# A change to a kernel

A Trainium2 kernel in raw Bass. Each change is traced through the code before it is run; then its result is given, and at the end why.

## The inputs

From the reference program:

~~~python
kernel_name = 'mk_seq_preln_d1_jaxref_r8_c5e590'
~~~

The reference program's inputs, by name, type and shape:

~~~text
L0_attn_x: float32 [8, 256, 256]
L0_attn_wq: float32 [256, 16, 128]
L0_attn_wk: float32 [256, 16, 128]
L0_attn_wv: float32 [256, 16, 128]
L0_attn_wo: float32 [16, 128, 256]
L0_ffn_gate_w: float32 [8, 256]
L0_ffn_w1: float32 [8, 256, 176]
L0_ffn_w3: float32 [8, 256, 176]
L0_ffn_w2: float32 [8, 176, 256]
L0_ffn_sw1: float32 [256, 352]
L0_ffn_sw3: float32 [256, 352]
L0_ffn_sw2: float32 [352, 256]
~~~

## The kernel

This version passes the check below. Parts that the changes do not touch are left out, as marked.

~~~python
from contextlib import ExitStack
import itertools
import numpy as np
import concourse.bass as bass
from concourse import mybir
F32 = mybir.dt.float32
F32R = mybir.dt.float32r
I32 = mybir.dt.int32
ALU = mybir.AluOpType
ACT = mybir.ActivationFunctionType
AX = mybir.AxisListType
P = 128
B, S, D = 8, 256, 256
N, H = 16, 128
DC = D // P
ST = S // P
G, GH = 4, 4
GW = GH * H
NT = B * ST
E, I = 8, 176
SI = 2 * I
UW = 2 * I
EPS = 1e-5
MASKED = -1e30
SCALE = float(H) ** -0.5
# ... lines 26 to 31 left out
GE = 3 * DC * GW
# ... lines 33 to 36 left out
TOP = 2
# ... lines 38 to 43 left out
NF = (TOP * SEQS * S - E * (P - 1) + P - 1) // P
# ... lines 45 to 49 left out
ESLOTS, NEAR = 12, 4
# ... lines 51 to 55 left out
def build(nc, x, wq, wk, wv, wo, gate_w, w1, w3, w2, sw1, sw3, sw2, cos_t, sin_t, mask_t, ident_t,
          order_t, base_t, own_t, route_t, plan_t, zero_t, out):
    ctx = ExitStack()
    with ctx:
        def sb(name, shape, dt=F32):
            return ctx.enter_context(nc.sbuf_tensor(name, shape, dt))
        def sem(name):
            return ctx.enter_context(nc.semaphore(name))
        resid = sb("resid", [P, NT, D])
        stage = sb("stage", [P, NSTAGE, CH])
        whl = [sb(f"w_{b}", [P, G * GE + N * D], F32R) for b in ("hi", "lo")]
        ident = sb("ident", [P, P])
        xn = sb("xn", [P, ST, D])
        xnt_all = [sb(f"xnt_{b}", [P, DC * S], F32R) for b in ("hi", "lo")]
        work = sb("work", [P, 2816])
        vbuf = [[sb(f"v_{b}{a}", [P, GW], F32R) for b in ("hi", "lo")] for a in range(2)]
        v_late = [sb(f"v_late{a}", [P, GW]) for a in range(2)]
# ... lines 73 to 95 left out
        pick = sb("pick", [P, TOP, ST * E])
        member = sb("member", [P, ST * E], F32R)
        prod = sb("prod", [P, 2, TOP, ST * E])
        red = sb("red", [P, 2, TOP, ST])
        slot = sb("slot", [P, TOP, ST], I32)
        own = sb("own", [P, ST])
# ... lines 102 to 110 stand in the diff
        def wos(b):
            return whl[b][:, G * GE:].rearrange("p (n d) -> p n d", n=N)
        xnt = [t[:, :].rearrange("p (c s) -> p c s", c=DC) for t in xnt_all]
        rope_cos = work[:, 0:1024].rearrange("p (a c s) -> p a c s", a=2, c=2)
        rope_sin = work[:, 1024:2048].rearrange("p (a c s) -> p a c s", a=2, c=2)
        roped = rope_cos
        prob = [work[:, 2048 + 384 * a:2432 + 384 * a] for a in range(2)]
        US = 2 * DC * UW
        ups_s = [whl[0][:, b * US:(b + 1) * US].rearrange("p (u c m) -> p u c m", u=2, c=DC) for b in range(2)]
        d0 = 2 * US
        DE = 4 * D
        downs_e = whl[0][:, d0:d0 + E * DE].rearrange("p (e k m) -> p e k m", e=E, k=2)
        UE = 2 * DC * UW
        ups_e = [whl[1][:, 0:E * UE].rearrange("p (e b c m) -> p b e c m", e=E, b=2, c=DC)[:, b] for b in range(2)]
        ends = (d0 + E * DE, E * UE)
        downs_s = [whl[b][:, ends[b]:ends[b] + SB * D].rearrange("p (n d) -> p n d", n=SB) for b in range(2)]
        assert max(ends) + SB * D <= G * GE
        back = [whl[1][:, t * TOP * D:(t + 1) * TOP * D].bitcast(F32) for t in range(NT)]
        assert NT * TOP * D <= E * UE
        above, later, sooner = (xn[:, :, :].rearrange("p t d -> p (t d)")[:, a * ST * E * E:(a + 1) * ST * E * E].rearrange(
            "p (t i j) -> p t i j", t=ST, i=E) for a in range(3))
        th = xn[:, 1, D // 2:D // 2 + NT]
        wtop = xn[:, 1, D // 2 + NT:D // 2 + 3 * NT].rearrange("p (c t) -> p c t", c=TOP)
        before, behind = (route[:, a * E * E:(a + 1) * E * E].rearrange("p (i j) -> p i j", i=E) for a in range(2))
# ... lines 135 to 143 left out
        act_s = [[t[:, 0:SB * P].rearrange("p (k m) -> p k m", k=SB) for t in two] for two in vbuf]
        acts_e = work[:, 2048:2048 + 4 * P].rearrange("p (a m) -> p a m", a=2)
        far = G * GE
        assert (ESLOTS - NEAR) * RW <= N * D
        x_slot = [stage_all[:, n * RW:(n + 1) * RW] for n in range(NEAR)]
        x_slot += [whl[1][:, far + n * RW:far + (n + 1) * RW].bitcast(F32) for n in range(ESLOTS - NEAR)]
# ... lines 150 to 160 left out
        plan_room = (xn[:, :, :].rearrange("p t d -> p (t d)"), work[:, 1024:1728])
        xs_d = nc.dram_tensor("rows_by_expert", (XROWS, RW), F32, kind="Internal").ap()
        res_d = nc.dram_tensor("results_by_token", (PAIRS + E * (S + P), D), F32, kind="Internal").ap()
        w_d = nc.dram_tensor("weights_split", (2, P, G * GE), F32, kind="Internal").ap()
        xt_d = nc.dram_tensor("rows_transposed", (B, P, ST * D), F32, kind="Internal").ap()
        bank = [ctx.enter_context(nc.psum_tensor(f"bank{a}", [P, 512], F32)) for a in range(8)]
        def cut(a, inner):
            return bank[a][:, :].rearrange("p (a b) -> p a b", b=inner)
        p_qk = [cut(0, S), cut(1, S)]
        p_v = bank[2]
# ... lines 171 to 175 left out
        p_gate = [bank[a][:, 0:ST * E].rearrange("p (t e) -> p t e", t=ST) for a in (4, 3, 7)]
        p_rank = [bank[a][:, 0:ST * E] for a in (3, 4, 7)]
        p_total = [bank[a][:, ST * E:ST * E + E] for a in (3, 4, 7)]
        def p_us(t, u):
            return bank[((0, 1), (2, 3), (4, 5))[t][u] if t < S1 else 1 - u]
        p_ue = [bank[0], bank[1]]
        p_as = [cut(2, P), cut(3, P)]
        p_yy = [bank[4], bank[5]]
# ... lines 184 to 198 left out
        kept = [sem(f"kept{a}") for a in range(2)]
        ups_in = sem("ups_in")
        downs_in = sem("downs_in")
        experts_in = sem("experts_in")
        stats_done = sem("stats_done")
        mv_done = sem("mv_done")
# ... lines 205 to 210 stand in the diff
        resid_done = sem("resid_done")
        v_ps = sem("v_ps")
        v_hi = sem("v_hi")
        v_lo = sem("v_lo")
        qk_ps = sem("qk_ps")
        rope_mul = sem("rope_mul")
# ... lines 217 to 284 left out
        came = [sem(f"came{a}") for a in range(NT)]
        fin_first = sem("fin_first")
        fin_done = sem("fin_done")
        fin_last = sem("fin_last")
        stored = sem("stored")
        pieces = []
# ... lines 291 to 297 stand in the diff
            for who in range(2):
# ... lines 299 to 344 stand in the diff
            pair = len(kept_at) % 2
            parts = [stage[:, RAW + 2 * pair + b, :].bitcast(F32R)[:, 0:width] for b in range(2)]
            add_piece(loads, [(lambda t: t[:, 0:width], parts[0], parts[1])])
            kept_at.append([(stage[0:r, RAW + 2 * pair + b, at:at + n], w_d[a, q:q + r, to:to + n])
                            for b, at, n, r, a, q, to in places])
        for u in range(2):
# ... lines 351 to 353 left out
        for n in range(0, SB, 2):
            loads, places = [], []
            for k in range(min(2, SB - n)):
                r = min(P, SI - (n + k) * P)
                loads.append((lambda t, r=r, k=k: t[0:r, k * D:(k + 1) * D], sw2[(n + k) * P:(n + k) * P + r, :]))
                places += [(b, k * D, D, r, b, 0, ends[b] + (n + k) * D) for b in range(2)]
            add_kept(loads, len(loads) * D, places)
        for e in range(E):
# ... lines 362 to 365 left out
            loads, places = [], []
            for k, r in ((0, P), (1, E_TAIL)):
                loads.append((lambda t, r=r, k=k: t[0:r, k * D:(k + 1) * D], w2[e][k * P:k * P + r, :]))
                places += [(b, k * D, D, r, 0, 0, d0 + e * DE + (2 * k + b) * D) for b in range(2)]
            places.append((0, D, D, E_TAIL, 0, 64, d0 + e * DE + 2 * D))
            add_kept(loads, 2 * D, places)
# ... lines 372 to 379 left out
        for n, (loads, _) in enumerate(pieces):
            total[slot_of(n)] += 16 * len(loads)
            staged_count.append(total[slot_of(n)])
        FIRST, LAST = 0, B - 1
        def split_schedule():
            heads = [(FIRST, h) for h in range(10) for _ in range(2)]
            heads += [(b, h) for b in range(1, LAST) for h in (0, 2, 4, 8, 10)]
            assert len(heads) == NP - EARLY
            plan = {}
            for n, where in enumerate(heads, EARLY):
                plan.setdefault(where, []).append(n)
# ... lines 391 to 397 left out
        def rope_sum(eng, h):
            a = h % 2
            eng.tensor_tensor(roped[:, a], rope_cos[:, a], rope_sin[:, a], ALU.add).then_inc(rope_add, 1)
        block = ctx.enter_context(nc.Block())
        @block.sync
        def _(sp):
            x_t = x.rearrange("b (t p) d -> p (b t) d", p=P)
            sp.dma_start(resid[:, 0:ST, :], x_t[:, 0:ST, :]).then_inc(x_in, 16)
            sp.dma_start(ident[:, :], ident_t).then_inc(ident_in, 16)
            def rows_in(t):
# ... lines 408 to 410 left out
                src = xt_d[t // ST][:, t % ST * D:(t % ST + 1) * D].rearrange("p (c s) -> p c s", c=DC)
                sp.dma_start(xs_slot[t % XSLOTS], src).then_inc(xs_in[t % XSLOTS], 16)
            cleared_parts = []
            def clear(k, half):
# ... lines 415 to 419 left out
                cleared_parts.append((k, half))
            def piece_in(n):
# ... lines 422 to 424 left out
                for view, src in pieces[n][0]:
                    sp.dma_start(view(stage[:, slot_of(n), :]), src).then_inc(staged[slot_of(n)], 16)
            for n in range(NATT):
                piece_in(n)
                if n == 2:
                    for dst, src in ((cosn, cos_t), (sinn, sin_t)):
                        sp.dma_start(dst[:, :], src).then_inc(tables_in, 16)
# ... lines 432 to 446 left out
            for lo, hi, part in ((E_TAIL, 64, 2), (E_TAIL, P, 3), (64 + E_TAIL, P, 2)):
                there = w_d[0, lo:hi, d0:d0 + E * DE].rearrange("p (e m) -> p e m", e=E)[:, :, part * D:(part + 1) * D]
                sp.dma_start(there, zero_t[0:(hi - lo) * E, 0:D].rearrange("(p e) d -> p e d", e=E)).then_inc(blank, 16)
            def keep(k):
                sp.wait_ge(w_lo[1], lo_count(NATT + k + 1, 1))
                for part, there in kept_at[k]:
                    sp.dma_start(there, part).then_inc(kept[k % 2], 16)
# ... lines 454 to 468 left out
            def free(g):
                sp.wait_ge(qk_ps, LAST * N + (g + 1) * GH)
                sp.wait_ge(v_ps, LAST * 2 * G + 2 * (g + 1))
            def part_in(a, lo, hi, done):
                sp.dma_start(whl[a][:, lo:hi].bitcast(F32), w_d[a, :, lo:hi]).then_inc(done, 16)
# ... lines 474 to 476 left out
            def tile_in(j):
# ... lines 478 to 481 left out
                at = first_tiles[0:1, 1, j:j + 1] if j < NF else late_tiles[0:1, 1, j - NF:j - NF + 1]
                row = nc.values_load(at, engines=(mybir.EngineType.SP,), min_val=0,
                                     max_val=XROWS - P, skip_runtime_bounds_check_because="a tile of the list")
                sp.dma_start(x_slot[j % ESLOTS], xs_d[bass.ds(row, P), :]).then_inc(x_got[j % ESLOTS], 16)
            for g in range(G):
# ... lines 487 to 491 left out
                if g == G - 1:
                    sp.wait_ge(rope_mul, B * N)
# ... lines 494 to 522 left out
            def result_in(t):
                src = res_d[t * TOP * P:(t + 1) * TOP * P, :].rearrange("(p c) d -> p (c d)", c=TOP)
                sp.dma_start(back[t], src).then_inc(came[t], 16)
# ... lines 526 to 543 left out
        def _(pe):
            def three(out, lhs, rhs, start, stop, more=False):
                for n, (a, b) in enumerate(((1, 0), (0, 0), (0, 1))):
                    mm = pe.matmul(out, lhs[a], rhs[b], start=start and n == 0, stop=stop and n == 2,
                                   skip_group_check=more)
                return mm
            def transpose_xn(b):
                pe.wait_ge(xn_done, b + 1)
                for c in range(DC):
                    for t in range(ST):
# ... lines 554 to 569 stand in the diff
            def scores(j):
                h, a = j % N, j % 2
                if j < WHOLE:
                    pe.wait_ge(rope_add, j + 1)
                else:
                    pe.wait_ge(qkt_lo, j + 1 - WHOLE)
                pe.matmul(p_s[a][:, 0, 0:P], roped[:, a, 0, 0:P], roped[:, a, 1, 0:P], start=True, stop=True)
                if j < WHOLE:
                    mm = pe.matmul(p_s[a][:, 1, :], roped[:, a, 0, P:2 * P], roped[:, a, 1, :], start=True, stop=True)
                else:
                    mm = three(p_s[a][:, 1, :], [qkt[a][b][:, 0, P:2 * P] for b in range(2)],
                               [qkt[a][b][:, 1, :] for b in range(2)], True, True)
                mm.then_inc(s_ps, 1)
            def transpose_probs(h):
                for k in range(3):
                    mm = pe.transpose(p_t[:, k, :], prob[h % 2][:, k * P:(k + 1) * P], ident[:, :])
                mm.then_inc(pt_ps, 1)
            def attend(h):
                g, cols = h // GH % 2, slice(h % GH * H, (h % GH + 1) * H)
                three(p_o[:, h % 2, :], [vbuf[g][b][:, cols] for b in range(2)],
# ... lines 590 to 592 left out
            def output(h):
                for t in range(ST):
                    mm = three(p_y[:, t, :], [att[h % 2][b][:, t * P:(t + 1) * P] for b in range(2)],
                               [wos(b)[:, h, :] for b in range(2)], h == 0 and t == 0,
                               h == N - 1 and t == ST - 1, more=True)
                mm.then_inc(y_ps, 1)
            def sequence(b):
                j0 = b * N
                soon = int(b is LAST)
                for h in range(12 if b is LAST else N):
                    pe.wait_ge(prob_done, j0 + h + 1)
                    transpose_probs(h)
                    if b is not LAST or h + 2 < N:
                        if b is not FIRST:
                            if h + soon == 6:
                                pe.wait_ge(xt2_cp, b)
                            if h + soon == 7:
                                pe.wait_ge(logit_done, b)
                            if h + soon == 12:
                                pe.wait_ge(place_done, 2 * b)
                        scores(j0 + h + 2)
# ... lines 614 to 621 stand in the diff
                        if b is LAST and unit < 2:
                            return
                        if h % 4 == 0:
# ... lines 625 to 632 stand in the diff
                        pe.wait_ge(rope_mul, j0 + 15)
                        transpose_xn(b + 1)
                    if b is not FIRST and h + soon in (4, 5):
                        pe.wait_ge(max_done[1], j0 + h + 3)
                        if h + soon == 4:
                            turn_rows(b, soon)
# ... lines 639 to 641 left out
                    if h % GH == 0:
                        pe.wait_ge(v_lo, b * 4 + h // GH + 1)
                        pe.wait_ge(v_hi, b * 8 + 2 * (h // GH) + 2)
                    attend(h)
                    if b is not FIRST and h + soon == 10:
                        pe.wait_ge(max_done[1], j0 + h + 3)
                        ranks(b, soon)
                    if h >= 1 or b is not FIRST:
                        pe.wait_ge(o_lo, j0 + h)
# ... lines 651 to 657 stand in the diff
                def probs(h):
                    pe.wait_ge(prob_done, j0 + h + 1)
                    transpose_probs(h)
                def attended(h):
                    pe.wait_ge(pt_lo, j0 + h + 1)
                    attend(h)
                def finished(h):
                    pe.wait_ge(o_lo, j0 + h + 1)
                    output(h)
# ... lines 667 to 669 left out
                pe.wait_ge(v_lo, B * G)
                pe.wait_ge(v_hi, B * 2 * G)
# ... lines 672 to 689 left out
            def turn_rows(n, a):
                pe.wait_ge(xn2_done, n)
                for t in range(ST):
                    for c in range(DC):
                        mm = pe.transpose(p_turn[a][:, t * DC + c, :], xn2[:, t, c * P:(c + 1) * P], ident[:, :])
                mm.then_inc(xt2_ps, 1)
            def gate_scores(n, a):
                pe.wait_ge(xt2_cp, n)
                for t in range(ST):
                    for c in range(DC):
                        mm = pe.matmul(p_gate[a][:, t, :], xt2[:, t * DC + c, :], gate_t[:, c, :], start=c == 0,
                                       stop=c == DC - 1)
                mm.then_inc(gate_ps, 1)
            def ranks(n, a):
                pe.wait_ge(routed, (n - 1) * RP + 4)
                pe.wait_ge(logit_done, n)
                first, second = member[:, 0:E], member[:, E:ST * E]
                pe.matmul(p_rank[a], order[:, 0, :], member[:, :], start=True, stop=False)
                pe.matmul(p_rank[a][:, E:ST * E], order[:, 1, :], first, start=False, stop=True)
                pe.matmul(p_total[a], order[:, 1, :], first, start=True, stop=False)
                pe.matmul(p_total[a], order[:, 1, :], second, start=False, stop=True).then_inc(rank_ps, 1)
            def up_s(t, u):
                if u == 0:
                    pe.wait_ge(xs_lo, t + 1)
                    if t == 0:
                        pe.wait_ge(rope_mul, B * N - 1)
                        pe.wait_ge(ups_in, 16)
                    elif t == 1:
                        pe.wait_ge(v_hi, B * 2 * G)
# ... lines 719 to 724 left out
                elif t == 0:
                    pe.wait_ge(rope_mul, B * N)
# ... lines 727 to 734 left out
                for c in range(DC):
                    mm = three(p_us(t, u)[:, 0:UW], [xs_t[b][:, t % 2, c, :] for b in range(2)],
                               [ups_s[b][:, u, c, :] for b in range(2)], c == 0, c == DC - 1)
                mm.then_inc(us_ps, 1)
            def turn_s(t):
# ... lines 740 to 744 left out
                for k in range(SB):
                    r = min(P, SI - k * P)
                    mm = pe.transpose(p_as[t % 2][0:r, k, :], acts_s[:, t % 2, k * P:k * P + r], ident[:, :])
                mm.then_inc(as_ps, 1)
            def down_s(t):
# ... lines 750 to 759 left out
                for k in range(SB):
                    r = min(P, SI - k * P)
                    mm = three(p_yy[t % 2][:, 0:D], [act_s[t % 2][b][0:r, k, :] for b in range(2)],
                               [downs_s[b][0:r, k, :] for b in range(2)], k == 0, k == SB - 1)
                mm.then_inc(ys_ps, 1)
            def turn_x(j):
# ... lines 766 to 768 left out
                for c in range(DC):
                    mm = pe.transpose(p_xe[:, c, :], x_slot[j % ESLOTS][:, c * P:(c + 1) * P], ident[:, :])
                mm.then_inc(xe_ps, 1)
            def up_e(j, e):
# ... lines 773 to 779 left out
                for c in range(DC):
                    mm = three(p_ue[j % 2][:, 0:UW], [xe_t[b][:, j % 2, c, :] for b in range(2)],
                               [ups_e[b][:, bass.ds(e, 1), c, :] for b in range(2)], c == 0, c == DC - 1)
                mm.then_inc(ue_ps, 1)
            def turn_e(j):
                pe.wait_ge(acts_e_done, j + 1)
                for k in range(2):
                    mm = pe.transpose(p_as[j % 2][:, k, :], acts_e[:, j % 2, k * P:(k + 1) * P], ident[:, :])
                mm.then_inc(ae_ps, 1)
# ... lines 789 to 801 left out
                pe.matmul(y, both, downs_e[0:64 + E_TAIL, bass.ds(e, 1), 1, 0:D], start=False, stop=False)
                pe.matmul(y, both, downs_e[0:64 + E_TAIL, bass.ds(e, 1), 1, D:2 * D], start=False, stop=True).then_inc(ye_ps, 1)
            def tile_expert(j):
                if j == NF:
                    pe.wait_ge(plan_done, 2)
                at = first_tiles[0:1, 0, j:j + 1] if j < NF else late_tiles[0:1, 0, j - NF:j - NF + 1]
# ... lines 808 to 817 stand in the diff
                values(0, c)
            for h in range(2):
                scores(h)
                pe.wait_ge(rope_mul, h + 1)
# ... lines 822 to 830 stand in the diff
            for b in range(1, B):
                sequence(b)
            closing()
            pe.wait_ge(first_plan_done, 2)
            e = {}
            for j in range(2):
# ... lines 837 to 840 left out
            pe.wait_ge(experts_in, 16 * (2 * G - 1))
# ... lines 842 to 880 left out
        def _(dve):
            def split_lo(n):
                _, seen = pieces[n]
                dve.wait_ge(w_hi, n + 1)
                for view, hi, lo in seen:
                    op = nc.vector.tensor_tensor(lo, view(stage[:, slot_of(n), :]), hi, ALU.subtract)
                op.then_inc(w_lo[0], 1)
# ... lines 888 to 892 left out
                dve.wait_ge(stats_done, b + 1)
                for t in range(ST):
                    op = nc.vector.bn_aggr(mv[:, t, :], stats[:, t, :])
                op.then_inc(mv_done, 1)
            def norm_x(b):
                dve.wait_ge(rstd_done, b + 1)
# ... lines 899 to 904 stand in the diff
                c = cosn[:, None, :].to_broadcast([P, 2, S])
                nc.vector.tensor_tensor(rope_cos[:, a], p_qk[a][:, :, :], c, ALU.mult)
            def rope_sines(h):
                a = h % 2
                for lo, hi in ((0, 64), (64, 0)):
                    sn = sinn[lo:lo + 64, None, :].to_broadcast([64, 2, S])
                    op = nc.vector.tensor_tensor(rope_sin[lo:lo + 64, a], p_qk[a][hi:hi + 64, :, :], sn,
                                                 ALU.mult)
                op.then_inc(rope_mul, 1)
# ... lines 914 to 921 left out
            def value_lo(g):
                v = vbuf[g % 2]
                nc.vector.tensor_tensor(v[1][:, :], p_v[:, :], v[0][:, :], ALU.subtract).then_inc(v_lo, 1)
            def probs_lo():
                nc.vector.tensor_tensor(pts[1][:, :, :], p_t[:, 0:2, :], pts[0][:, :, :],
                                        ALU.subtract).then_inc(pt_lo, 1)
            def att_lo(h):
                a = h % 2
                nc.vector.tensor_tensor(att[a][1][:, :], p_o[:, a, :], att[a][0][:, :],
                                        ALU.subtract).then_inc(o_lo, 1)
            def xnt_low(b):
                dve.wait_ge(xnt_hi, b + 1)
                nc.vector.tensor_tensor(xnt[1][:, :, :], p_qk[0][:, :, :], xnt[0][:, :, :],
                                        ALU.subtract).then_inc(xnt_lo, 1)
            def sequence(b):
                j0 = b * N
                soon = int(b is LAST)
                for h in range(12 if b is LAST else N):
# ... lines 940 to 952 left out
                    if h == 11 and b is LAST:
                        dve.wait_ge(rope_mul, B * N)
                        dve.wait_ge(rope_add, B * N - 1)
                        rope_sum(nc.vector, N - 1)
                    if h == 11 and b is not LAST:
                        xnt_low(b + 1)
                    if h % 4 == 1 and (b is not LAST or h < 12):
                        dve.wait_ge(v_hi, b * 8 + 3 + h // 2)
                        value_lo((h // GH + 1) % G)
                    dve.wait_ge(o_hi, j0 + h + 1)
                    att_lo(h)
                    if h == 0 and b is not FIRST:
                        residual(b - 1)
                    if b is not FIRST:
# ... lines 967 to 979 left out
                    if b is not LAST:
                        if h == 4:
                            if b is FIRST:
# ... lines 983 to 992 left out
                    for n in split_now(b, h):
                        if lo_by(n) == 0:
                            split_lo(n)
# ... lines 996 to 1045 left out
            def rows_norm(n, b):
                dve.wait_ge(rstd2_done, n)
                for t in range(ST):
                    op = nc.vector.tensor_scalar(xn2[:, t:t + 1, 0:D], resid[:, bass.ds(b * ST + t, 1), :], mv[:, t, 0:1],
                                                 rstd[:, t:t + 1], ALU.subtract, ALU.mult)
# ... lines 1051 to 1079 left out
            def rows_low(t):
                dve.wait_ge(xs_hi, t + 1)
                nc.vector.tensor_tensor(xs_t[1][:, t % 2], xs_slot[t % XSLOTS], xs_t[0][:, t % 2], ALU.subtract).then_inc(xs_lo, 1)
# ... lines 1083 to 1087 left out
            def low_s(t):
                dve.wait_ge(as_hi, t + 1)
                for lo, hi, r in ((0, SB - 1, P), (SB - 1, SB, S_TAIL)):
                    op = nc.vector.tensor_tensor(act_s[t % 2][1][0:r, lo:hi, :], p_as[t % 2][0:r, lo:hi, :],
                                                 act_s[t % 2][0][0:r, lo:hi, :], ALU.subtract)
# ... lines 1093 to 1098 left out
            def low_x(j):
                dve.wait_ge(xe_hi, j + 1)
                nc.vector.tensor_tensor(xe_t[1][:, j % 2], p_xe[:, 0:DC, :], xe_t[0][:, j % 2],
                                        ALU.subtract).then_inc(xe_lo, 1)
# ... lines 1103 to 1106 left out
            def low_e(j):
                dve.wait_ge(ae_hi, j + 1)
                a = j % 2
                nc.vector.tensor_tensor(act_e[1][:, a, 0, :], p_as[a][:, 0, :], act_e[0][:, a, 0, :], ALU.subtract)
                nc.vector.tensor_tensor(act_e[0][64:64 + E_TAIL, a, 1, :], p_as[a][0:E_TAIL, 1, :],
                                        act_e[0][0:E_TAIL, a, 1, :], ALU.subtract).then_inc(ae_lo, 1)
# ... lines 1113 to 1116 left out
            def plan_tiles(which, part):
                late = which == 1
                n = NL if late else NF
# ... lines 1120 to 1133 left out
                result = late_tiles if late else first_tiles
                done = plan_done if late else first_plan_done
                if part == 0:
                    if late:
                        dve.wait_ge(plan_in, 16)
                        dve.wait_ge(place_done, 2 * B)
                        step(nc.vector.tensor_tensor(count, base[:, :], first_row, ALU.subtract))
                    else:
# ... lines 1142 to 1144 left out
                        step(nc.vector.scalar_tensor_tensor(count, base[:, :], -float(P - 1), first_row, ALU.add, ALU.subtract))
                    step(nc.vector.tensor_tensor(over, count[:, :, None].to_broadcast([P, E, 16]),
                                                 steps[:, None, :].to_broadcast([P, E, 16]), ALU.is_gt))
                if part == 1:
                    step(nc.vector.tensor_reduce(tiles, over, AX.X, ALU.add))
                    if late:
                        nc.vector.tensor_tensor(skip, tiles, taken[:, 1:E + 1], ALU.subtract)
                        step(nc.vector.tensor_tensor(rest, tiles, taken[:, 0:E], ALU.subtract))
                if part == 2:
                    step(nc.vector.tensor_tensor(sums, (rest if late else tiles)[:, None, :].to_broadcast([P, E, E]), upto,
                                                 ALU.mult))
                    step(nc.vector.tensor_reduce(upto_n, sums, AX.X, ALU.add))
                    if not late:
                        step(nc.vector.tensor_scalar(most[:, 1:E + 1], upto_n, float(NF), 1.0, ALU.min, ALU.mult))
                        nc.vector.tensor_tensor(taken[:, 0:E], most[:, 1:E + 1], most[:, 0:E], ALU.subtract)
                if part == 3:
                    step(nc.vector.tensor_tensor(past, upto_n[:, None, :].to_broadcast([P, n, E]),
                                                 tile_n[:, :, None].to_broadcast([P, n, E]), ALU.is_le))
                if part == 4:
                    nc.vector.tensor_reduce(tile_x, past, AX.X, ALU.add)
                    step(nc.vector.tensor_tensor(held, past, (skip if late else tiles)[:, None, :].to_broadcast([P, n, E]),
                                                 ALU.mult))
                if part == 5:
                    step(nc.vector.tensor_reduce(tile_d, held, AX.X, ALU.add))
                    if late:
                        step(nc.vector.tensor_scalar(tile_d, tile_d, taken[:, 0:1], 1.0, ALU.subtract, ALU.mult))
                if part == 6:
                    nc.vector.tensor_scalar(result[:, 0, :], tile_x, float(E - 1), 1.0, ALU.min, ALU.mult).then_inc(done, 1)
                    step(nc.vector.scalar_tensor_tensor(tile_a, tile_d, -float(P), tile_r, ALU.mult, ALU.add))
                    nc.vector.scalar_tensor_tensor(result[:, 1, :], tile_x, float(REGION), tile_a, ALU.mult,
                                                   ALU.add).then_inc(done, 1)
# ... lines 1176 to 1179 left out
                dve.wait_ge(fin_last, 2 * (t - BY_POOL) + 1)
                nc.vector.scalar_tensor_tensor(resid[:, t, :], back[t][:, D:], wtop[:, 1, t:t + 1], resid[:, t, :],
                                               ALU.mult, ALU.add).then_inc(fin_last, 1)
            nc.vector.memset(mhalf[:, :], -0.5)
            dve.wait_ge(x_in, 16)
            norm_stats(0)
# ... lines 1186 to 1194 stand in the diff
                rope_sines(h)
            def early_max(h):
                dve.wait_ge(s_ps, h + 1)
# ... lines 1198 to 1205 stand in the diff
            dve.wait_ge(v_hi, 1)
            value_lo(0)
            dve.wait_ge(rope_add, 1)
            dve.wait_ge(qk_ps, 3)
            rope_cosines(2)
            dve.wait_ge(exp_done[1], 1)
# ... lines 1212 to 1216 left out
            sequence(FIRST)
# ... lines 1218 to 1276 left out
        def _(act):
            def split_hi(n):
                _, seen = pieces[n]
                if n == NATT:
                    wait_pieces(act, NATT)
                if n >= NATT + 2:
                    act.wait_ge(kept[n % 2], kept_count(n - NATT - 2))
                act.wait_ge(staged[slot_of(n)], staged_count[n])
# ... lines 1285 to 1293 stand in the diff
            def exps(j, h):
                a = h % 2
                for t, c in ((0, slice(0, P)), (1, slice(P, 3 * P))):
                    act.wait_ge(max_done[t], j + 1)
                    nc.scalar.activation(prob[a][:, c], prob[a][:, c], ACT.Exp, bias=bias[:, a, t:t + 1], scale=-1.0,
                                         accum_out=rsum[:, a, t:t + 1]).then_inc(exp_done[t], 1)
# ... lines 1300 to 1304 left out
            def xnt_high(b):
                act.wait_ge(xnt_ps, b + 1)
                nc.scalar.copy(xnt[0][:, :, :], p_qk[0][:, :, :]).then_inc(xnt_hi, 1)
            def sequence(b):
                j0 = b * N
                soon = int(b is LAST)
                for h in range(12 if b is LAST else N):
                    act.wait_ge(pt_ps, j0 + h + 1)
                    nc.scalar.copy(pt_late[:, :], p_t[:, 2, :])
                    nc.scalar.copy(pts[0][:, :, :], p_t[:, 0:2, :]).then_inc(pt_hi, 1)
# ... lines 1315 to 1322 left out
                    if h == 11 and b is not LAST:
                        xnt_high(b + 1)
                    if h % 2 == 1 and (b is not LAST or h < 12):
                        act.wait_ge(v_ps, b * 8 + 3 + h // 2)
                        values_hi((2 + h // 2) % 8)
                    act.wait_ge(o_ps, j0 + h + 1)
                    nc.scalar.copy(att[h % 2][0][:, :], p_o[:, h % 2, :]).then_inc(o_hi, 1)
                    if b is LAST and h == 11:
                        rows_high(0)
                    if b is not FIRST:
# ... lines 1333 to 1338 left out
                    if b is FIRST and h == 9:
                        act.wait_ge(order_in, 16)
                        nc.scalar.copy(order[:, :, :], xt2[:, 0:2, :]).then_inc(order_set, 1)
            def closing():
                j0 = LAST * N
                def probs_high(h):
                    act.wait_ge(pt_ps, j0 + h + 1)
                    nc.scalar.copy(pt_late[:, :], p_t[:, 2, :])
                    nc.scalar.copy(pts[0][:, :, :], p_t[:, 0:2, :]).then_inc(pt_hi, 1)
# ... lines 1348 to 1350 left out
                def attended(h):
                    act.wait_ge(o_ps, j0 + h + 1)
                    nc.scalar.copy(att[h % 2][0][:, :], p_o[:, h % 2, :]).then_inc(o_hi, 1)
# ... lines 1354 to 1372 left out
            def rows_turned(n, a):
                act.wait_ge(xt2_ps, n)
                nc.scalar.copy(xt2[:, :, :], p_turn[a][:, :, :]).then_inc(xt2_cp, 1)
            def logits(n, a):
                act.wait_ge(gate_ps, n)
                nc.scalar.copy(pair[:, 1, :], p_gate[a].rearrange("p t e -> p (t e)")).then_inc(logit_done, 1)
            def rows_high(t):
                act.wait_ge(xs_in[t % XSLOTS], 16 * (t // XSLOTS + 1))
                if t == 0:
                    act.wait_ge(qk_ps, B * N)
                    act.wait_ge(v_ps, B * 2 * G)
                if t >= 2:
                    act.wait_ge(us_ps, 2 * t - 2)
                nc.scalar.copy(xs_t[0][:, t % 2], xs_slot[t % XSLOTS]).then_inc(xs_hi, 1)
# ... lines 1387 to 1391 left out
            def high_s(t):
# ... lines 1393 to 1395 left out
                for lo, hi, r in ((0, SB - 1, P), (SB - 1, SB, S_TAIL)):
                    op = nc.scalar.copy(act_s[t % 2][0][0:r, lo:hi, :], p_as[t % 2][0:r, lo:hi, :])
                op.then_inc(as_hi, 1)
            def high_x(j):
                act.wait_ge(xe_ps, j + 1)
                nc.scalar.copy(xe_t[0][:, j % 2], p_xe[:, 0:DC, :]).then_inc(xe_hi, 1)
# ... lines 1402 to 1404 left out
            def high_e(j):
                act.wait_ge(ae_ps, j + 1)
                nc.scalar.copy(act_e[0][:, j % 2], p_as[j % 2][:, 0:2, :]).then_inc(ae_hi, 1)
            def result(j):
# ... lines 1409 to 1411 left out
                nc.scalar.copy(y_slot[j % YSLOTS], p_yy[j % 2][:, 0:D]).then_inc(ye_cp, 1)
            def copy_rows():
                act.wait_ge(xn2_done, B)
                nc.scalar.copy(twin[:, :, 0:D], xn2[:, :, 0:D]).then_inc(twin_done, 1)
            def scale(t):
                act.wait_ge(came[t], 16)
                if t >= XSLOTS:
                    act.wait_ge(fin_done, t - XSLOTS + 1)
                for c in range(TOP):
                    op = nc.scalar.activation(scaled[t % XSLOTS][:, c * D:(c + 1) * D], back[t][:, c * D:(c + 1) * D], ACT.Copy,
                                              scale=wtop[:, c, t:t + 1])
# ... lines 1423 to 1429 stand in the diff
            values_hi(0)
# ... lines 1431 to 1440 stand in the diff
            sequence(FIRST)
            for b in range(1, B):
                sequence(b)
            closing()
            high_x(0)
# ... lines 1446 to 1487 left out
        def _(pool):
# ... lines 1489 to 1493 left out
            def low(h):
                a = h % 2
                nc.gpsimd.tensor_tensor(qkt[a][1][:, :, :], roped[:, a], qkt[a][0][:, :, :],
                                        ALU.subtract).then_inc(qkt_lo, 1)
            def sequence(b):
                j0 = b * N
                soon = int(b is LAST)
                for h in range(13 if b is LAST else N):
                    if b is not LAST or h + 3 < N - 1:
# ... lines 1503 to 1508 stand in the diff
                        if h + soon == 10:
                            first_place(b)
                        if h + soon == 11:
                            weigh(b)
                        if h + soon == 12:
# ... lines 1514 to 1523 left out
                    if b is not FIRST:
# ... lines 1525 to 1555 left out
                    for n in split_now(b, h - 1):
                        if lo_by(n) == 1:
                            split_lo(n)
                for n in split_now(b, N - 1):
                    if lo_by(n) == 1:
                        split_lo(n)
            def split_lo(n):
                _, seen = pieces[n]
                pool.wait_ge(w_hi, n + 1)
                for view, hi, lo in seen:
                    op = nc.gpsimd.tensor_tensor(lo, view(stage[:, slot_of(n), :]), hi, ALU.subtract)
                op.then_inc(w_lo[1], 1)
# ... lines 1568 to 1576 left out
            def sooner_first(n):
# ... lines 1578 to 1581 left out
                nc.gpsimd.tensor_tensor(later, later, sooner, ALU.subtract).then_inc(routed, 1)
# ... lines 1583 to 1589 left out
            def address(n, b):
# ... lines 1591 to 1593 left out
                nc.gpsimd.tensor_tensor(gaps[:, bass.ds(b * ST, ST)], red[:, 1, 0, :], red[:, 1, 1, :],
                                        ALU.subtract).then_inc(routed, 1)
# ... lines 1596 to 1606 left out
                nc.gpsimd.indirect_dma_start(
                    out=xs_d, out_offset=bass.IndirectOffsetOnAxis(ap=slot[:, c, t:t + 1], axis=0),
                    in_=row, in_offset=None).then_inc(scattered, 16)
            def results_out(j, tiles):
                pool.wait_ge(ye_cp, tiles)
                nc.gpsimd.indirect_dma_start(
# ... lines 1613 to 1628 stand in the diff
            for b in range(1, B):
                sequence(b)
            pool.wait_ge(scattered, 64 * (B - 1))
            rsqrt(mv2_done, vare2_done, rstd2_done, B, ST)
            for c, rows in enumerate((xn2, twin)):
                op = nc.gpsimd.tensor_scalar(rows[:, :, D].bitcast(I32), own[:, :], float(c), 1.0, ALU.add, ALU.mult)
# ... lines 1635 to 1665 left out
def shape_constants():
    fraction = (np.float32(2.0) * np.arange(H // 2, dtype=np.float32)) / np.float32(H)
# ... lines 1668 to 1672 left out
    def every(row):
        return np.broadcast_to(np.asarray(row, np.float32), (P, len(row))).copy()
# ... lines 1675 to 1691 left out
def kernel(**inputs):
# ... lines 1693 to 1696 left out
    for name, a in [(n, inputs[n]) for n in _INS] + list(shape_constants().items()):
        a = np.ascontiguousarray(a)
        arrays[f"in_{name}"] = a
        args.append(nc.dram_tensor(f"in_{name}", a.shape, mybir.dt.from_np(a.dtype), kind="ExternalInput").ap())
    args.append(nc.dram_tensor("out_x", (B, S, D), F32, kind="ExternalOutput").ap())
# ... lines 1702 to 1704 left out
~~~

## The check

Each version is built for the chip and then run in the instruction-level simulator with its race detector on. The run must end, and the outputs must be finite and agree with the reference within bounds. A version can fail by a data race, a semaphore race, a deadlock, NaN or inf, wrong values, a read of memory that it has not written, or a refusal by the build. The simulator fills memory that was never written with NaN and refuses most reads of bytes that still belong to an earlier tile.

## Change 1, to the kernel above

~~~diff
--- before.py
+++ after.py
@@ -102,9 +102,11 @@
         gaps = sb("gaps", [P, NT])
         tally = sb("tally", [P, 2, E + 1])
         most, taken = tally[:, 0, :], tally[:, 1, :]
-        def wqk(m, b, g):
-            at = g * GE + m * DC * GW
-            return whl[b][:, at:at + DC * GW].rearrange("p (c n h) -> p c n h", c=DC, n=GH)
+        def wqk_pair(b, g, c, a):
+            at = g * GE + (2 * c + a) * GW
+            return whl[b][:, at:at + GW]
+        def wqk(m, b, g, c, n):
+            return wqk_pair(b, g, c, n // 2)[:, (2 * m + n % 2) * H:(2 * m + n % 2 + 1) * H]
         def wvs(b, g):
             at = g * GE + 2 * DC * GW
             return whl[b][:, at:at + DC * GW].rearrange("p (c m) -> p c m", c=DC)
@@ -205,6 +207,10 @@
         vare_done = sem("vare_done")
         rstd_done = sem("rstd_done")
         xn_done = sem("xn_done")
+        first_xn = sem("first_xn")
+        first_ps = sem("first_ps")
+        first_hi = sem("first_hi")
+        first_lo = sem("first_lo")
         xnt_ps = sem("xnt_ps")
         xnt_hi = sem("xnt_hi")
         xnt_lo = sem("xnt_lo")
@@ -291,7 +297,7 @@
         def lo_by(n):
             if n >= NATT:
                 return 1
-            return int(n not in (0, 2, 3, 4))
+            return int(n not in (0, 2, 3, 5))
         def lo_count(n, who):
             return sum(lo_by(m) == who for m in range(n))
         def wait_pieces(eng, n):
@@ -299,46 +305,40 @@
                 wait(eng, w_lo[who], lo_count(n, who))
         def add_piece(loads, seen):
             pieces.append((loads, seen))
-        def add_first_group():
-            def pair_of(n, c):
-                loads, seen = [], []
-                for m, w in enumerate((wq, wk)):
-                    part = lambda t, m=m: t[:, m * 2 * H:(m + 1) * 2 * H]
-                    loads.append((part, w[c * P:(c + 1) * P, n:n + 2, :].rearrange("p n h -> p (n h)")))
-                    dst = [wqk(m, b, 0)[:, c, n:n + 2].rearrange("p n (two j) -> p n two j", two=2) for b in range(2)]
-                    seen.append((lambda t, m=m: t[:, m * 2 * H:(m + 1) * 2 * H].rearrange("p (n j two) -> p n two j", two=2,
-                                                                                          j=H // 2), dst[0], dst[1]))
-                add_piece(loads, seen)
+        def add_pair(g, a):
             for c in range(DC):
-                pair_of(0, c)
-            for c in range(DC):
-                add_piece([(lambda t: t, wv[c * P:(c + 1) * P, 0:GH, :].rearrange("p n h -> p (n h)"))],
-                          [(lambda t: t, wvs(0, 0)[:, c], wvs(1, 0)[:, c])])
-            for c in range(DC):
-                pair_of(2, c)
-        def add_group(g):
-            for m, w in enumerate((wq, wk)):
-                for c in range(DC):
-                    src = w[c * P:(c + 1) * P, g * GH:(g + 1) * GH, :].rearrange("p n h -> p (n h)")
-                    dst = [wqk(m, b, g)[:, c].rearrange("p n (two j) -> p n two j", two=2) for b in range(2)]
-                    add_piece([(lambda t: t, src)],
-                              [(lambda t: t.rearrange("p (n j two) -> p n two j", two=2, j=H // 2), dst[0], dst[1])])
+                n = g * GH + 2 * a
+                loads = [(lambda t, m=m: t[:, m * 2 * H:(m + 1) * 2 * H],
+                          w[c * P:(c + 1) * P, n:n + 2, :].rearrange("p n h -> p (n h)")) for m, w in enumerate((wq, wk))]
+                dst = [wqk_pair(b, g, c, a).rearrange("p (a two j) -> p a two j", two=2, j=H // 2) for b in range(2)]
+                add_piece(loads, [(lambda t: t.rearrange("p (a j two) -> p a two j", two=2, j=H // 2), dst[0], dst[1])])
+        def add_values(g):
             for c in range(DC):
                 src = wv[c * P:(c + 1) * P, g * GH:(g + 1) * GH, :].rearrange("p n h -> p (n h)")
                 add_piece([(lambda t: t, src)], [(lambda t: t, wvs(0, g)[:, c], wvs(1, g)[:, c])])
-        def add_output(g):
-            for n in range(g * GH, (g + 1) * GH, 2):
-                src = wo[n:n + 2].rearrange("n h d -> h n d")
-                add_piece([(lambda t: t.rearrange("p (n d) -> p n d", n=2), src)],
-                          [(lambda t: t.rearrange("p (n d) -> p n d", n=2), wos(0)[:, n:n + 2], wos(1)[:, n:n + 2])])
-        add_first_group()
-        add_group(1)
-        add_output(0)
-        add_group(2)
-        add_output(1)
-        add_group(3)
-        add_output(2)
-        add_output(3)
+        def add_output(n):
+            src = wo[n:n + 2].rearrange("n h d -> h n d")
+            add_piece([(lambda t: t.rearrange("p (n d) -> p n d", n=2), src)],
+                      [(lambda t: t.rearrange("p (n d) -> p n d", n=2), wos(0)[:, n:n + 2], wos(1)[:, n:n + 2])])
+        add_pair(0, 0)
+        add_values(0)
+        add_pair(0, 1)
+        for g in range(1, G):
+            add_pair(g, 0)
+            add_values(g)
+            add_output((g - 1) * GH)
+            add_pair(g, 1)
+            add_output((g - 1) * GH + 2)
+        add_output(N - GH)
+        add_output(N - 2)
+        def pieces_for(what, h):
+            at = 3 * DC + 4 * DC * (h // GH)
+            if what == "output":
+                late = h // GH == G - 1
+                return at + (1 if late else 5) if h % GH < 2 else at + (2 if late else 8)
+            if what == "values":
+                return at + 3 + h % GH
+            return at + (2 if h % GH < 2 else 7)
         NATT = len(pieces)
         kept_at = []
         def add_kept(loads, width, places):
@@ -554,16 +554,19 @@
                         mm = pe.transpose(p_qk[0][:, c, t * P:(t + 1) * P],
                                           xn[:, t, c * P:(c + 1) * P], ident[:, :])
                 mm.then_inc(xnt_ps, 1)
-            def project(h):
+            def project(h, first=False):
                 for m in range(2):
                     for c in range(DC):
-                        w = [wqk(m, b, h // GH)[:, c, h % GH] for b in range(2)]
+                        if first and m == 0:
+                            pe.wait_ge((first_lo, xnt_lo)[c], 1)
+                            wait_pieces(pe, c + 1)
+                        w = [wqk(m, b, h // GH, c, h % GH) for b in range(2)]
                         mm = three(p_qk[h % 2][:, m, :], w, [xnt[b][:, c] for b in range(2)],
                                    c == 0, c == DC - 1)
                 mm.then_inc(qk_ps, 1)
-            def values(unit, c):
+            def values(unit, c, into=p_v):
                 g, t = unit // 2, unit % 2
-                mm = three(p_v[:, :], [xnt[b][:, c, t * P:(t + 1) * P] for b in range(2)],
+                mm = three(into[:, :], [xnt[b][:, c, t * P:(t + 1) * P] for b in range(2)],
                            [wvs(b, g)[:, c] for b in range(2)], c == 0, c == DC - 1)
                 if c == DC - 1:
                     mm.then_inc(v_ps, 1)
@@ -614,8 +617,8 @@
                     if b is not LAST or h + 4 < N:
                         if h == 12:
                             pe.wait_ge(xnt_lo, b + 2)
-                        if b is FIRST and h in (0, 4, 8):
-                            wait_pieces(pe, (10, 18, 26)[h // 4])
+                        if b is FIRST and h in (0, 2, 4, 6, 8, 10):
+                            wait_pieces(pe, pieces_for("heads", h))
                         project((h + 4) % N)
                     unit = (2 + h // 2) % (2 * G)
                     def half_values():
@@ -625,8 +628,10 @@
                             pe.wait_ge(v_hi, b * 8 + 2 + h // 2)
                         if h % 4 == 2:
                             pe.wait_ge(v_lo, b * 4 + 2 + h // 4)
+                        if b is FIRST and h == 0:
+                            pe.wait_ge(v_lo, 1)
                         if b is FIRST and h in (0, 1, 4, 5, 8, 9):
-                            wait_pieces(pe, (11, 19, 27)[h // 4] + h % 4)
+                            wait_pieces(pe, pieces_for("values", h))
                         values(unit, h % 2)
                     half_values()
                     if h == 11 and b is not LAST:
@@ -651,7 +656,7 @@
                         if h == 1:
                             wait(pe, resid_done, b)
                         if b is FIRST and h % 2 == 1:
-                            wait_pieces(pe, (13, 21, 29, 31)[h // 4] + h % 4 // 2)
+                            wait_pieces(pe, pieces_for("output", h - 1))
                         output((h - 1) % N)
             def closing():
                 j0 = LAST * N
@@ -808,10 +813,13 @@
                 return nc.values_load(at, engines=(mybir.EngineType.PE,), min_val=0,
                                       max_val=E - 1, skip_runtime_bounds_check_because="an expert of the list")
             pe.wait_ge(ident_in, 16)
-            transpose_xn(0)
-            pe.wait_ge(xnt_lo, 1)
-            wait_pieces(pe, 2)
-            project(0)
+            pe.wait_ge(first_xn, 1)
+            for c in range(DC):
+                pe.transpose(p_qk[c][:, 0, 0:P], xn[:, 0, c * P:(c + 1) * P], ident[:, :])
+            pe.wait_ge(xn_done, 1)
+            for c, done in enumerate((first_ps, xnt_ps)):
+                pe.transpose(p_qk[c][:, 0, P:2 * P], xn[:, 1, c * P:(c + 1) * P], ident[:, :]).then_inc(done, 1)
+            project(0, first=True)
             project(1)
             wait_pieces(pe, 4)
             for c in range(DC):
@@ -822,9 +830,8 @@
                 wait_pieces(pe, 6)
                 project(h + 2)
                 if h == 0:
-                    pe.wait_ge(v_lo, 1)
                     for c in range(DC):
-                        values(1, c)
+                        values(1, c, bank[7])
             sequence(FIRST)
             pe.wait_ge(route_in, 64)
             pe.wait_ge(order_set, 1)
@@ -899,6 +906,8 @@
                 for t in range(ST):
                     op = nc.vector.tensor_scalar(xn[:, t, :], resid[:, b * ST + t, :], mv[:, t, 0:1],
                                                  rstd[:, t:t + 1], ALU.subtract, ALU.mult)
+                    if b is FIRST and t == 0:
+                        op.then_inc(first_xn, 1)
                 op.then_inc(xn_done, 1)
             def rope_cosines(h):
                 a = h % 2
@@ -1186,9 +1195,11 @@
             norm_mv(0)
             norm_x(0)
             split_lo(0)
-            xnt_low(0)
-            for n in (2, 3, 4):
-                split_lo(n)
+            for c, (ready, done) in enumerate(((first_hi, first_lo), (xnt_hi, xnt_lo))):
+                dve.wait_ge(ready, 1)
+                nc.vector.tensor_tensor(xnt[1][:, c, :], p_qk[c][:, 0, :], xnt[0][:, c, :], ALU.subtract).then_inc(done, 1)
+            split_lo(2)
+            split_lo(3)
             def rope(h):
                 dve.wait_ge(qk_ps, h + 1)
                 rope_cosines(h)
@@ -1198,8 +1209,7 @@
                 mask_and_max(h)
             dve.wait_ge(tables_in, 32)
             rope(0)
-            dve.wait_ge(rope_mul, 1)
-            rope_sum(nc.vector, 0)
+            split_lo(5)
             rope(1)
             dve.wait_ge(mask_in, 16)
             early_max(0)
@@ -1285,9 +1295,9 @@
                 for view, hi, lo in seen:
                     op = nc.scalar.copy(hi, view(stage[:, slot_of(n), :]))
                 op.then_inc(w_hi, 1)
-            def values_hi(unit):
+            def values_hi(unit, out=p_v):
                 dst = (vbuf[unit // 2 % 2][0], v_late[unit // 2 % 2])[unit % 2]
-                nc.scalar.copy(dst[:, :], p_v[:, :]).then_inc(v_hi, 1)
+                nc.scalar.copy(dst[:, :], out[:, :]).then_inc(v_hi, 1)
             def qkt_high(h):
                 a = h % 2
                 nc.scalar.copy(qkt[a][0][:, :, :], roped[:, a]).then_inc(qkt_hi, 1)
@@ -1423,7 +1433,9 @@
                 op.then_inc(scaled_done, 1)
             for n in range(2):
                 split_hi(n)
-            xnt_high(0)
+            for c, (ready, done) in enumerate(((first_ps, first_hi), (xnt_ps, xnt_hi))):
+                act.wait_ge(ready, 1)
+                nc.scalar.copy(xnt[0][:, c, :], p_qk[c][:, 0, :]).then_inc(done, 1)
             for n in range(2, 8):
                 split_hi(n)
             act.wait_ge(v_ps, 1)
@@ -1431,10 +1443,10 @@
             split_hi(8)
             split_hi(9)
             exps(0, 0)
-            act.wait_ge(v_ps, 2)
-            values_hi(1)
             act.wait_ge(inv_done, 1)
             normalise(0)
+            act.wait_ge(v_ps, 2)
+            values_hi(1, bank[7])
             split_hi(10)
             split_hi(11)
             exps(1, 1)
@@ -1503,6 +1515,9 @@
                         pool.wait_ge(rope_mul, j0 + h + 4)
                         pool.wait_ge(s_ps, j0 + h + 2)
                         rope_sum(nc.gpsimd, (h + 3) % N)
+                    if b is FIRST and h == 0:
+                        split_lo(10)
+                        split_lo(11)
                     if b is not FIRST:
                         if h + soon == 9:
                             choose(b)
@@ -1613,16 +1628,19 @@
                     out=res_d, out_offset=bass.IndirectOffsetOnAxis(ap=x_slot[j % ESLOTS][:, D:RW].bitcast(I32), axis=0),
                     in_=y_slot[j % YSLOTS], in_offset=None).then_inc(y_out[j % YSLOTS], 16)
             rsqrt(mv_done, vare_done, rstd_done, 1, ST)
-            for n in (1, 5, 6, 7, 8):
-                split_lo(n)
+            split_lo(1)
+            split_lo(4)
+            pool.wait_ge(rope_mul, 1)
+            rope_sum(nc.gpsimd, 0)
+            split_lo(6)
             pool.wait_ge(rope_mul, 2)
             rope_sum(nc.gpsimd, 1)
-            split_lo(9)
-            split_lo(10)
+            split_lo(7)
+            split_lo(8)
             pool.wait_ge(rope_mul, 3)
             pool.wait_ge(s_ps, 1)
             rope_sum(nc.gpsimd, 2)
-            split_lo(11)
+            split_lo(9)
             sequence(FIRST)
             pool.wait_ge(route_in, 64)
             pool.wait_ge(own_in, 16)
~~~

### Trace

1. Hunks in order.
   - `wqk_pair`/`wqk`: new layout of q/k weights in `whl`.
   - Semaphores `first_xn`, `first_ps`, `first_hi`, `first_lo` added.
   - `lo_by`: DVE set becomes 0, 2, 3, 5.
   - Piece list reordered; `pieces_for` added.
   - `project(first=True)`, `values(into=...)`.
   - PE sequence: new counts, and a `v_lo` wait at h=0.
   - PE prologue: transposes over banks 0 and 1; unit 1 goes into `bank[7]`.
   - `norm_x` increments `first_xn`.
   - DVE prologue: per-chunk low part, `split_lo(5)`, `rope_sum(0)` dropped.
   - ACT prologue: per-chunk copies; `values_hi(1, bank[7])` moved after `normalise(0)`.
   - Pool: `rope_sum(0)` taken over; splits 10 and 11 moved into sequence h=0.

2. Layout. `at = g*GE + (2*c+a)*GW` gives offsets 0, 512, 1024, 1536 in a group, ending at 2048; `wvs` starts at `2*DC*GW` = 2048. No overlap. A stage row holds q at 0..255 and k at 256..511, so with "(a j two)" a runs over 4 blocks of 128, a = 2m+n. The target "(a two j)" puts that block at (2m+n)*128, and `wqk` reads `(2*m + n%2)*H`. Same place, same even/odd split. Head 2: n//2=1, the pair `add_pair(0,1)`. The op is [P,4,2,64], the shape the old `add_group` used. Legal on all three engines.

3. Piece numbers. 0,1 pair(0,0); 2,3 values; 4,5 pair(0,1). Group 1: 6,7 pair; 8,9 values; 10 output(0); 11,12 pair; 13 output(2). Group 2 is 14..21, group 3 is 22..29, and 30,31 are outputs 12 and 14. NATT is 32, as before (6+8*3+2).

4. `pieces_for`. At h=0, base 6: heads 8 covers 6,7; values 9 and 10 cover 8 and 9. h=2: heads 13 covers 11,12. Outputs: h=1 asks `pieces_for("output",0)`=11 (piece 10); h=3 gives 14 (piece 13). h=6: base 14, heads 21 covers 19,20. h=8: heads 24 covers 22,23; values 25. h=10: heads 29 covers 27,28. h=13: argument 12, base 30, 31 covers piece 30; h=15: 32. Heads wait on even h only; `project` at odd h uses the same pair already waited for. All counts are sufficient.

5. Do the low-part counts keep index order per engine? DVE issues 0, 2, 3, 5; pool 1, 4, 6, 7, 8, 9, 10, 11, then `split_now`. With 20 FIRST entries and NATT=32, piece 12+2h is scheduled at h. `lo_count(4,·)` is 3 and 1, `lo_count(6,·)` is 4 and 2. Each engine's k-th increment is the piece meant, with one engine per semaphore, so no ambiguous wait arises.

6. First transposes. PE writes bank 0 and bank 1 for t=0 after `first_xn`, then t=1 after `xn_done`; bank 0 signals `first_ps`, then bank 1 signals `xnt_ps`. Could ACT read bank 0 while PE writes it? PE's next write is in bank 1, and matmuls complete in program order, so `first_ps` covers both bank 0 transposes. ACT waits `first_ps` then `xnt_ps`; DVE waits `first_hi` then `xnt_hi`. ACT on bank 1 with DVE on bank 0 is a different bank, hence no collision.

7. `project(0, first=True)`: c=0 waits `first_lo` 1 and piece 0, then writes bank 0, whose readers ended with `first_lo`. c=1 waits `xnt_lo` 1 and pieces 0,1. DVE may still read bank 1 meanwhile; PE writes only bank 0. `project(1)` overwrites bank 1 after `xnt_lo`. An opening matmul clears the bits of its bank, and the c=0/c=1 group of m=0 has no other opener between. Totals of `xnt_ps/hi/lo` still reach 1, so the `b + 1` and `b + 2` waits hold.

8. `rope_sum(0)` on pool: `pool.wait_ge(rope_mul, 1)` covers both products of DVE. `scores(0)` waits `rope_add` 1. DVE overwrites `rope_cos[:,0]` in `rope_cosines(2)` after `rope_add` 1, and after `early_max(0)` waited `s_ps` 1. `rope(1)` uses half 1. The incrementer of `rope_add` is pool alone in the prologue, so values keep their heads.

9. `bank[7]`. The definitions of `p_s`, `p_t`, `p_o`, `p_y` are in lines left out, so its other owner is unseen. Whoever it is: the visible writers after `values(1,...)` are `scores(1)`, then `sequence(FIRST)`. An owner first written by `attend` or `output` is protected: at h=0 PE has `pe.wait_ge(v_hi, b * 8 + 2 * (h // GH) + 2)` = 2, ahead of `attend(0)`, and `output(0)` comes at h=1. The use of bank 7 as third choice in `p_gate` and `p_rank`, with banks 4 and 3 first, suggests the output accumulator. `output` opens with `h == 0 and t == 0`, which clears bits left by the values matmuls.

10. Removed `pe.wait_ge(v_lo, 1)` before unit 1: it protected bank 2 from `value_lo(0)`. Unit 2 writes bank 2 in `half_values` at h=0, now behind `v_lo` ≥ 1 and `v_hi` ≥ 2. At h=2, `v_lo` ≥ 2 as before. Unit 1's copy targets `v_late[0]`, ACT's third-party readers waiting on `v_hi` 2.

11. Deadlock, prologue. ACT: splits 0,1, two copies, splits 2..7, `v_ps` 1. PE: `values(0)` needs pieces 0..3 (DVE 0,2,3; pool 1). `scores(0)` needs pool's `rope_add` 1, after pool's split 4, which needs only `w_hi` 5. `project(2)` needs DVE's 5, issued after `rope(0)`, whose `qk_ps` 1 exists. ACT's later `v_ps` 2 follows `normalise(0)`: `inv_done` needs DVE past `qk_ps` 3, which PE reaches without `v_hi` 2. PE asks for `v_hi` 2 only in the sequence. No cycle.

12. Deadlock, pool's 10 and 11. They follow `rope_sum(3)` (`rope_mul` 4, `s_ps` 2). PE needs piece 10 at h=1 in `output(0)`, after `scores(3)` of the same h, which itself needs `rope_add` 4. So nothing new is awaited. ACT splits 10 and 11 before its sequence. h=2 needs 12: pool at h=1 after `rope_sum(4)`, wanting `project(4)` and `scores(2)`, both PE h=0. h=8 needs piece 24 from pool h=7, which wants `project(10)` at PE h=6. h=10 needs 28 from pool h=9, which wants `project(12)` at h=8. All lie earlier. Slot waits of SP are left out; with in-order pieces and low parts in near order, nothing visible closes a loop.

13. Last-batch reuse of `whl`: `free(g)` waits per group on `qk_ps` and `v_ps`, and group extents are unchanged.

14. Weighing: no fault follows from the printed lines. The riskiest new access is unit 1 in `bank[7]`, closed by the `v_hi` ≥ 2 wait before `attend(0)`, with the bank's owner unseen. Next is bank 2, closed by `pe.wait_ge(v_lo, 1)` at h=0. The forecast is a pass.

Verdict before the run: it passes the check (chance of passing: 87 in 100).

### Result

The version passed the check. It also gave the right result on a Trainium2 chip.

## Why change 1 passed

A near version failed with a data race:

~~~text
PsumBankConflict: PSUM bank conflict (core 0): Activation READ(bank0) and the earlier PE WRITE(bank0) both use PSUM bank 0, partitions 0-31, and nothing orders them: the earlier instruction is PE instruction #4 and engine Activation is only synchronized with PE instructions through #3.
Prior Instruction I-869 :  PE Matmult out=[dt.float32@bank0_set+384:[[512, 128], [1, 128]]] in=[dt.float32@ident_set:[[128, 128], [1, 128]], dt.float32@xn_set+384:[[512, 128], [1, 128]]] start_tensor_calc=True stop_tensor_calc=True is_transpose=True tile_size=(128, 128) tile_position=(0, 0)  update:S[xnt_ps]++1
[cut]
~~~

From that version to this one:

~~~diff
--- before.py
+++ after.py
@@ -816,8 +816,8 @@
             pe.wait_ge(first_xn, 1)
             for c in range(DC):
-                pe.transpose(p_qk[0][:, c, 0:P], xn[:, 0, c * P:(c + 1) * P], ident[:, :])
+                pe.transpose(p_qk[c][:, 0, 0:P], xn[:, 0, c * P:(c + 1) * P], ident[:, :])
             pe.wait_ge(xn_done, 1)
             for c, done in enumerate((first_ps, xnt_ps)):
-                pe.transpose(p_qk[0][:, c, P:2 * P], xn[:, 1, c * P:(c + 1) * P], ident[:, :]).then_inc(done, 1)
+                pe.transpose(p_qk[c][:, 0, P:2 * P], xn[:, 1, c * P:(c + 1) * P], ident[:, :]).then_inc(done, 1)
             project(0, first=True)
             project(1)
@@ -1198,5 +1198,5 @@
             for c, (ready, done) in enumerate(((first_hi, first_lo), (xnt_hi, xnt_lo))):
                 dve.wait_ge(ready, 1)
-                nc.vector.tensor_tensor(xnt[1][:, c, :], p_qk[0][:, c, :], xnt[0][:, c, :], ALU.subtract).then_inc(done, 1)
+                nc.vector.tensor_tensor(xnt[1][:, c, :], p_qk[c][:, 0, :], xnt[0][:, c, :], ALU.subtract).then_inc(done, 1)
             split_lo(2)
             split_lo(3)
@@ -1436,5 +1436,5 @@
             for c, (ready, done) in enumerate(((first_ps, first_hi), (xnt_ps, xnt_hi))):
                 act.wait_ge(ready, 1)
-                nc.scalar.copy(xnt[0][:, c, :], p_qk[0][:, c, :]).then_inc(done, 1)
+                nc.scalar.copy(xnt[0][:, c, :], p_qk[c][:, 0, :]).then_inc(done, 1)
             for n in range(2, 8):
                 split_hi(n)
~~~

The tightest place is the opening transpose, where ACT starts on chunk 0 while PE is still transposing chunk 1. `pe.transpose(p_qk[c][:, 0, P:2 * P], ...).then_inc(done, 1)` keeps it right. Chunk 0 lies wholly in bank 0 and chunk 1 in bank 1. `first_ps` comes from the last transpose into bank 0, so ACT's read of bank 0 meets only a PE write to bank 1.

The near version wrote `p_qk[0][:, c, P:2 * P]`, with both chunks in bank 0. Its fourth transpose, the one with `update:S[xnt_ps]++1` and output `bank0_set+384`, follows the `first_ps` transpose. ACT, released by `first_ps`, was synchronised with PE "through #3" only, and read bank 0 beside instruction #4. The columns differ, but the bank and the partitions are shared.

The rule stands in the message and in the Trainium skill's PSUM page: two engines on one bank and quadrant must be ordered, whatever the columns.

Later accesses hold too. `pe.wait_ge((first_lo, xnt_lo)[c], 1)` lets `project(0, first=True)` overwrite bank 0 only after DVE has read it, while the rest of chunk 1's work is in bank 1. `project(1)` follows the `xnt_lo` wait. The near version was shown in the simulator; its effect on a chip is not run.

The trace in hindsight. The forecast was right. Step 6 decided it: it named the ACT read against the PE write and closed it by the different bank, which is exactly the pair of the near version's message. Step 7 closed the reuse of bank 0 and bank 1 by `project`.

One statement in step 9 is incomplete: after `values(1, c, bank[7])` the prologue still runs `project(3)` (`project(h + 2)` at h=1) besides `scores(1)`. It writes `p_qk[1]`, which is bank 1, so the conclusion about `bank[7]` is unchanged. 

Step 9 rested on a guess about who owns `bank[7]`, step 5 on an unseen `EARLY` for "piece 12+2h", and step 12 left SP's slot waits unseen. The pass settles these three for the simulator, and the right result on a chip agrees with it; neither shows the hidden lines.

To carry over. When a PSUM result is signalled in parts so that a reader can start early, check that the producer's later parts go to another bank, or another quadrant; disjoint columns of one bank do not suffice. Then check that each bank's signal comes from its last write.
